# A change to a kernel

A Trainium2 kernel in raw Bass. Each change is traced through the code before it is run; then its result is given, and at the end why.

## The inputs

The reference program's inputs, by name, type and shape:

~~~text
x: float32 [8, 256, 256]
ctx_1024: float32 [8, 256, 256]
mask_BxSxS2_ik1: int32 [8, 256, 256]
L0_xattn_Wq: float32 [256, 256]
L0_xattn_bq: float32 [256]
L0_xattn_Wk: float32 [256, 256]
L0_xattn_bk: float32 [256]
L0_xattn_Wv: float32 [256, 256]
L0_xattn_bv: float32 [256]
L0_xattn_Wo: float32 [256, 256]
L0_xattn_bo: float32 [256]
L0_ffn_router_W: float32 [256, 8]
L0_ffn_router_b: float32 [8]
L0_ffn_W1: float32 [8, 256, 1024]
L0_ffn_b1: float32 [8, 1024]
L0_ffn_W2: float32 [8, 1024, 256]
L0_ffn_b2: float32 [8, 256]
L1_xattn_w_q: float32 [1024, 256]
L1_xattn_w_k: float32 [1024, 256]
L1_xattn_w_v: float32 [1024, 256]
L1_xattn_w_o: float32 [256, 1024]
L1_ffn_gate_w: float32 [8, 256]
L1_ffn_w1: float32 [8, 1024, 256]
L1_ffn_w2: float32 [8, 256, 1024]
L1_ffn_w3: float32 [8, 1024, 256]
L2_ffn_CB: float32 [256, 256]
L2_ffn_SCB: float32 [256]
L2_ffn_bias: float32 [256]
L3_xattn_Wq: float32 [256, 256]
L3_xattn_bq: float32 [256]
L3_xattn_Wk: float32 [256, 256]
L3_xattn_bk: float32 [256]
L3_xattn_Wv: float32 [256, 256]
L3_xattn_bv: float32 [256]
L3_ffn_w1: float32 [1024, 256]
L3_ffn_conv_w: float32 [1024, 1, 3]
L3_ffn_conv_b: float32 [1024]
L3_ffn_w2: float32 [256, 1024]
~~~

## The kernel

This version passes the check below. Parts that the changes do not touch are left out, as marked.

~~~python
from contextlib import ExitStack, contextmanager
import concourse.bass as bass
from concourse import mybir
F32 = mybir.dt.float32
F32R = mybir.dt.float32r
BF16 = mybir.dt.bfloat16
I32 = mybir.dt.int32
U32 = mybir.dt.uint32
ALU = mybir.AluOpType
ACT = mybir.ActivationFunctionType
AX = mybir.AxisListType
P = 128
B, S, D = 8, 256, 256
DK = D // P
TT = B * S // P
TB = S // P
H = 16
# ... lines 18 to 40 left out
def layer_norm(nc, top, tag, x, xt, ident, first=None, router=None):
    SLOTS = 2
    with top.stage() as ctx:
        def sb(name, shape, dt=F32):
            return ctx.enter_context(nc.sbuf_tensor(tag + name, shape, dt))
# ... lines 46 to 54 left out
        block = ctx.enter_context(nc.Block())
# ... lines 56 to 63 left out
        def _(dve):
# ... lines 65 to 70 left out
            dve.tensor_tensor(diff[:, :], stats[:, :, 1], stats[:, :, 4], ALU.subtract).then_inc(comb, 1)
# ... lines 72 to 92 left out
            for b in range(B):
                if b >= SLOTS and not router:
                    dve.wait_ge(transposed, b - SLOTS + 1)
                for t in range(b * TB, (b + 1) * TB):
                    dve.tensor_scalar(xn[:, t if router else t % (SLOTS * TB), :], x[:, t, :], mean[:, t:t + 1],
                                      rstd[:, t:t + 1], ALU.subtract, ALU.mult).then_inc(normed, 1)
        @block.tensor
        def _(pe):
# ... lines 101 to 119 left out
            if router:
                logits(B - 1).then_inc(logits_done, 1)
        @block.scalar
        def _(act):
            act.wait_ge(comb, 6)
            act.activation(root[:, :], vareps[:, :], ACT.Sqrt).then_inc(rooted, 1)
            for b in range(B):
                act.wait_ge(transposed, b + 1)
                act.activation(xt[:, :, b * S:(b + 1) * S], tp[:, b % SLOTS, :, :], ACT.Copy).then_inc(evacuated, 1)
# ... lines 129 to 132 left out
def attention0(nc, top, x, xt, io, consts):
    G, NG, W = 4, H // 4, 32
    U = H // 2
# ... lines 136 to 139 left out
    with top.stage() as ctx:
        def sb(name, shape, dt=F32):
            return ctx.enter_context(nc.sbuf_tensor("a0_" + name, shape, dt))
        wq, wk, wv = (sb(n, [P, DK, D]) for n in ("wq", "wk", "wv"))
# ... lines 144 to 153 left out
        V = sb("V", [P, 2, TB, H, W])
        top_s = sb("top_s", [P, TB, H])
        mpart, mrest = sb("mpart", [H, 3, S], BF16), sb("mrest", [H, S])
        pT = sb("pT", [P, 2, 2, TB, S])
# ... lines 158 to 160 left out
        ps = ctx.enter_context(nc.psum_tensor("a0_ps", [P, 8, 512], F32))
# ... lines 162 to 175 left out
        block = ctx.enter_context(nc.Block())
# ... lines 177 to 189 left out
        def _(sp):
            sp.sem_inc(stacked, 16)
            sp.sem_inc(mrow_landed, 16)
            def load(b, s):
                sp.wait_ge(v_proj, b + 1)
# ... lines 195 to 218 left out
            def feed(b, s):
                sp.wait_ge(pv_done, b * U + 2)
# ... lines 221 to 239 left out
        def _(pe):
            pe.sem_inc(v_proj, 2)
            pe.sem_inc(pv_done, 2)
# ... lines 243 to 245 left out
            def project(b, s, half, left=1):
                pe.wait_ge(ctx_in[s], half * 16 + 16)
                pe.wait_ge(norm_done, left)
                for n, (w, src, done) in enumerate(((wq, xt, q_proj), (wk, ctxT, k_proj))):
# ... lines 250 to 254 left out
                    mm.then_inc(done, 1)
# ... lines 256 to 260 left out
                mm.then_inc(v_proj, 1)
            def scores(b, s, before):
# ... lines 263 to 266 left out
                for u in range(U):
                    if u >= 2:
                        pe.wait_ge(max_done, b * U + (u - 1))
                    elif before is not None:
                        pe.wait_ge(exp_done, before * U + (U - 1 + u))
                    for j in range(2):
                        h, bank = 2 * u + j, ps[:, 2 * (u % 2) + j, :]
# ... lines 274 to 278 left out
                    mm.then_inc(s_ready, 1)
# ... lines 280 to 284 left out
            def weigh(b, s):
                pe.wait_ge(mrow_landed, (b + 1) * 48 + 16)
                pe.wait_ge(v_out, b + 1)
                for u in range(U + 1):
                    if u < U:
                        if u >= 2:
                            pe.wait_ge(exp_done, b * U + (u - 1))
                        else:
                            pe.wait_ge(max_done, b * U + (U - 1 + u))
                        for j in range(2):
                            h, bank = 2 * u + j, ps[:, 2 * (u % 2) + j, :]
# ... lines 296 to 301 left out
                    if u > 0:
                        m = u - 1
                        n, g0 = m // 2, 2 * (m % 2)
                        pe.wait_ge(exp_done, b * U + (m + 1))
# ... lines 306 to 311 left out
                        mm.then_inc(pv_done, 1)
# ... lines 313 to 317 left out
            def output(b):
# ... lines 319 to 324 left out
            def batch(b, s, half, last):
# ... lines 326 to 330 left out
                pe.wait_ge(v_out, b + 1 if last else b + 2)
                pe.wait_ge(lo_done, b * 2 + 2 if last else b * 2 + 4)
# ... lines 333 to 341 left out
        def _(pool):
# ... lines 343 to 350 left out
            def batch(b, s, half, last):
                if not last:
                    pool.wait_ge(pv_done, b * U + 2)
# ... lines 354 to 356 left out
        def _(act):
            act.wait_ge(weights, 16 * 7)
            def split(b, first=False):
# ... lines 360 to 362 left out
                for n, done in enumerate((q_proj, k_proj)):
                    act.wait_ge(done, b + 1)
# ... lines 365 to 368 left out
                for n in range(2):
                    act.wait_ge(rest_done, b * 2 + (n + 1))
                    act.activation(part[:, 1, n, :, :], rest[:, n, :, :], ACT.Copy).then_inc(mid_done, 1)
            def split_maxima(b):
                act.wait_ge(mt_ready, b + 1)
                act.wait_ge(mrow_landed, b * 48 + 16)
                act.mul(mpart[:, 0, :], ps[0:H, 4, 0:S], -1.0).then_inc(mhi_done, 1)
                act.wait_ge(mrest_done, b + 1)
                act.activation(mpart[:, 1, :], mrest[:, :], ACT.Copy).then_inc(mmid_done, 1)
            def batch(b, s, half, last):
                if not last:
                    split(b + 1)
                for u in range(U):
                    act.wait_ge(st_ready, b * U + (u + 1))
                    act.wait_ge(pv_done, b * U + (u + 1))
                    act.activation(pT[:, u % 2, :, :, :].rearrange("p j t n -> p j (t n)"),
                                   ps[:, 2 * (u % 2):2 * (u % 2) + 2, :], ACT.Exp,
                                   scale=float(D0) ** -0.5).then_inc(exp_done, 1)
                if not last:
# ... lines 388 to 392 left out
        def _(dve):
# ... lines 394 to 396 left out
            for s in range(2):
                dve.memset(V[:, s, :, :, :], 0.0).then_inc(ones_set, 1)
# ... lines 399 to 401 left out
            dve.memset(V[:, :, :, :, D0:D0 + 1].rearrange("p s t h w -> p (s t) h w"), 1.0).then_inc(ones_set, 1)
            dve.wait_ge(weights, 16 * 7)
            def prepare(b, s, half):
# ... lines 405 to 408 left out
                for n in range(2):
                    dve.wait_ge(hi_done, b * 2 + (n + 1))
                    for c in range(DK):
                        a = dve.scalar_tensor_tensor(out=rest[:, n, c, :], in0=ps[:, 6 + n, c * S:(c + 1) * S],
                                                     scalar=bqk[:, n, c:c + 1], in1=part[:, 0, n, c, :],
                                                     op0=ALU.add, op1=ALU.subtract)
                    a.then_inc(rest_done, 1)
                for n in range(2):
                    dve.wait_ge(mid_done, b * 2 + (n + 1))
                    dve.tensor_tensor(part[:, 2, n, :, :], rest[:, n, :, :], part[:, 1, n, :, :], ALU.subtract
                                      ).then_inc(lo_done, 1)
                dve.wait_ge(v_proj, b + 3)
                dve.wait_ge(ones_set, 5)
                dve.tensor_tensor(V[:, s, :, :, 0:D0], ps[:, 6, :].rearrange("p (t h w) -> p t h w", t=TB, h=H),
                                  bv[:, :].rearrange("p (h w) -> p h w", h=H).unsqueeze(1).to_broadcast([P, TB, H, D0]),
                                  ALU.add).then_inc(v_out, 1)
            def reciprocals(b):
                dve.wait_ge(sums_landed, b * (16 * G) + 16 * G)
                dve.reciprocal(recip[:, :], sums[:, :]).then_inc(recip_done, 1)
            def maxima(b, before):
                for u in range(U):
                    if u == 3 and before is not None:
                        reciprocals(before)
                    dve.wait_ge(s_ready, b * U + (u + 1))
                    dve.tensor_reduce(top_s[:, :, 2 * u:2 * u + 2].rearrange("p t j -> p j t"),
                                      ps[:, 2 * (u % 2):2 * (u % 2) + 2, :].rearrange("p j (t k) -> p j t k", t=TB),
                                      AX.X, ALU.max).then_inc(max_done, 1)
            def split_maxima(b):
                dve.wait_ge(mhi_done, b + 1)
                dve.scalar_tensor_tensor(out=mrest[:, :], in0=ps[0:H, 4, 0:S], scalar=-1.0, in1=mpart[:, 0, :],
                                         op0=ALU.mult, op1=ALU.subtract).then_inc(mrest_done, 1)
                dve.wait_ge(mmid_done, b + 1)
                dve.tensor_tensor(mpart[:, 2, :], mrest[:, :], mpart[:, 1, :], ALU.subtract).then_inc(mlo_done, 1)
            def batch(b, s, half, last):
                if not last:
                    dve.wait_ge(pv_done, b * U + 2)
                    prepare(b + 1, 1 - s, half)
                for c in range(2):
                    dve.wait_ge(pv_done, b * U + (4 * c + 6))
                    dve.wait_ge(l_ready, b * 2 + 1)
                    dve.tensor_copy(oraw[:, 2 * c:2 * c + 2, :].rearrange("p a n -> p (a n)"), ps[:, 4 + c, :]
                                    ).then_inc(o_out, 1)
                if last:
                    reciprocals(b)
                else:
                    maxima(b + 1, b)
                for c in range(2):
                    dve.wait_ge(l_ready, b * 2 + (c + 2))
                    dve.wait_ge(wo_ready, b + 1)
                    dve.tensor_tensor(onorm[:, 2 * c:2 * c + 2, :].rearrange("p a n -> p (a n)"),
                                      oraw[:, 2 * c:2 * c + 2, :].rearrange("p a n -> p (a n)"), ps[:, 6 + c, :],
                                      ALU.mult).then_inc(norm_done, 1)
                if not last:
                    split_maxima(b + 1)
                dve.wait_ge(wo_ready, b + 2)
                xs = x[:, bass.ds(b * TB, TB), :]
                dve.tensor_tensor(xs, ps[:, 5, :].rearrange("p (t d) -> p t d", t=TB), xs, ALU.add
                                  ).then_inc(resid_done, 1)
            prepare(0, 0, 0)
            maxima(0, None)
            split_maxima(0)
            every_batch(dve, batch)
# ... lines 471 to 479 stand in the diff
        high = [sb("w%s_high" % n, [P, DK, H * W], F32R) for n in "qkv"] + [sb("wo_high", [P, U, D], F32R)]
        low = [sb("w%s_low" % n, [P, DK, H * W], F32R) for n in "qkv"] + [sb("wo_low", [P, U, D], F32R)]
# ... lines 482 to 489 stand in the diff
        prob, pT = (work[:, i * 4 * TRI:(i + 1) * 4 * TRI].rearrange("p (s i n) -> p s i n", s=2, i=2)
                    for i in range(2))
        in_V = V[:, :, :, :].rearrange("p t h w -> p (t h w)")
        raw = [r.rearrange("p (a n) -> p a n", a=w.shape[1])
# ... lines 494 to 507 stand in the diff
        block = ctx.enter_context(nc.Block())
        def every_step(engine, step):
            for n in range(OUT):
                step(0, n)
            with engine.Fori(0, B // 2 - 1) as pair:
                for n in range(OUT, OUT + 2 * U):
                    step(pair, n)
            for n in range(OUT + (B - 2) * U, OUT + B * U):
                step(0, n)
        def is_unit(n):
            return 0 <= n < B * U
        def upto(pair, n, each=1, of=1):
            return pair * (2 * U // of * each) + (n + 1) * each
        @block.sync
        def _(sp):
# ... lines 523 to 525 left out
            for n, (name, w_in, before) in enumerate((("a1_wq", wq_in, None), ("a1_wk", wk_in, None),
                                                      ("a1_wv", wv_in, wq_split), ("a1_wo", wo_in, wk_split))):
                if before is not None:
                    sp.wait_ge(before, 1)
                sp.dma_start(raw[n], io[name].rearrange("k p n -> p k n")).then_inc(w_in, 16)
                if n < 2:
                    load(n, n)
            with sp.Fori(0, B // 2 - 1) as pair:
                for s in range(2):
                    sp.wait_ge(src_split, pair * 4 + (2 * s + 2))
                    load(pair * 2 + (2 + s), s)
        @block.tensor
        def _(pe):
            pe.sem_inc(wo_ready, 12)
            def three(out, left, right, start=True, stop=True):
                todo = [(a, b, c) for a, b in PASSES for c in range(len(left[0]))]
                for i, (a, b, c) in enumerate(todo):
                    mm = pe.matmul(out, left[a][c], right[b][c], start=start and i == 0,
                                   stop=stop and i == len(todo) - 1)
# ... lines 545 to 559 stand in the diff
                pe.wait_ge(o_low, upto(pair, m // U * U + c0 + 1))
                if m == 0:
                    pe.wait_ge(wo_split, 1)
                if m % U == 0:
                    pe.wait_ge(resid_done, 1 + upto(pair, m // U - 1, 1, U))
                for c in (c0, c0 + 1):
                    mm = three(ps[:, OB, t * S:(t + 1) * S],
                               [[a[:, m // U % 2 * U + c, t * P:(t + 1) * P]] for a in o], [[w[:, c, :]] for w in wo],
                               start=(c == 0), stop=(c == U - 1))
                mm.then_inc(wo_ready, 1)
# ... lines 570 to 578 stand in the diff
                                          consts["ident"][:, :])
# ... lines 580 to 596 stand in the diff
                if u % U == 0:
                    pe.wait_ge(src_split, upto(pair, u // U, 2, U))
# ... lines 599 to 625 stand in the diff
        @block.scalar
        def _(act):
            def split(pair, b):
# ... lines 629 to 635 stand in the diff
            split(0, 0)
            for n, (w_in, done) in ((1, (wk_in, wk_high)), (2, (wv_in, wv_high)), (3, (wo_in, wo_high))):
                act.wait_ge(w_in, 16)
                act.activation(high[n][:, :, :], raw[n], ACT.Copy).then_inc(done, 1)
            def turned(pair, u):
                act.wait_ge(t_ready, upto(pair, u))
                if u >= 2:
                    act.wait_ge(pv_done, upto(pair, u - 2))
                act.activation(pT[:, u % 2, 0, :], ps[:, TB_, 0:TRI], ACT.Copy).then_inc(t_out0, 1)
            def exps(pair, u):
                s = u % 2
                act.wait_ge(s_ready, upto(pair, u))
                act.wait_ge(bias_done, upto(pair, u))
                if u == 0:
                    act.wait_ge(wo_split, 1)
                if u >= 2:
                    act.wait_ge(t_ready, upto(pair, u - 2))
                    act.wait_ge(recip_done, upto(pair, u - 2))
# ... lines 654 to 689 stand in the diff
                    split(pair, (n + 6) // U)
            every_step(act, step)
# ... lines 692 to 700 stand in the diff
            dve.tensor_tensor(low[0][:, :, :], raw[0], high[0][:, :, :], ALU.subtract).then_inc(wq_split, 1)
            dve.wait_ge(wk_high, 1)
            dve.tensor_tensor(low[1][:, :, :], raw[1], high[1][:, :, :], ALU.subtract).then_inc(wk_split, 1)
            dve.wait_ge(wv_high, 1)
            dve.tensor_tensor(low[2][:, :, :], raw[2], high[2][:, :, :], ALU.subtract).then_inc(wv_split, 1)
            def out_parts(pair, u):
# ... lines 707 to 715 stand in the diff
                dve.tensor_tensor(xs, ps[:, OB, :].rearrange("p (t d) -> p t d", t=TB), xs, ALU.add
                                  ).then_inc(resid_done, 1)
            def turned(pair, u):
                dve.wait_ge(t_ready, upto(pair, u))
                if u >= 2:
                    dve.wait_ge(pv_done, upto(pair, u - 2))
                dve.tensor_copy(pT[:, u % 2, 1, :], ps[:, TB_ + 1, 0:TRI]).then_inc(t_out1, 1)
            def maxima(pair, u):
                s = u % 2
                dve.wait_ge(s_ready, upto(pair, u))
                if u >= 2:
# ... lines 727 to 743 stand in the diff
                if u >= 2:
                    dve.wait_ge(shares_done, upto(pair, u - 2, TB))
# ... lines 746 to 768 stand in the diff
                    parts(pair, n)
            every_step(dve, step)
        @block.gpsimd
        def _(pool):
            def split(pair, b):
                s = b % 2
                pool.wait_ge(src_high, upto(pair, b, 2, U))
                pool.tensor_tensor(src[:, s, 1, 1, :, :], ctx_raw[:, s, :, :], src[:, s, 1, 0, :, :], ALU.subtract
                                   ).then_inc(src_split, 1)
                pool.tensor_tensor(src[:, s, 0, 1, :, :], xt[:, :, bass.ds(pair * (2 * S) + b * S, S)],
                                   src[:, s, 0, 0, :, :], ALU.subtract).then_inc(src_split, 1)
            def shares(pair, u):
                s = u % 2
                pool.wait_ge(recip_done, upto(pair, u))
                for t in range(TB):
                    part = prob[:, s, :, t * P:(P if t == 0 else TRI)]
                    pool.tensor_tensor(part, part, recip[:, s, t, :].unsqueeze(2).to_broadcast([P, 2, P * (t + 1)]),
# ... lines 786 to 793 stand in the diff
                    pool.wait_ge(wo_high, 1)
                    pool.tensor_tensor(low[3][:, :, :], raw[3], high[3][:, :, :], ALU.subtract).then_inc(wo_split, 1)
            every_step(pool, step)
def chained(engine, sem):
    count = [0]
    def step(ins):
        count[0] += 1
        ins.then_inc(sem, 1)
        engine.wait_ge(sem, count[0])
    return step
def gates0(nc, top, logits, hot, weight, consts):
    with top.stage() as ctx:
        def sb(name, shape, dt=F32):
            return ctx.enter_context(nc.sbuf_tensor("g0_" + name, shape, dt))
        bias, rank = consts["rb0"], consts["rank"]
# ... lines 809 to 811 left out
        block = ctx.enter_context(nc.Block())
        def over_e(a):
            return a[:, :].unsqueeze(2).to_broadcast([P, TT, E])
        def over_t(a):
            return a[:, :].unsqueeze(1).to_broadcast([P, TT, E])
        @block.scalar
        def _(act):
            act.wait_ge(shifted, 1)
            act.activation(ex[:, :, :], lb[:, :, :], ACT.Exp).then_inc(exped, 1)
        @block.vector
        def _(dve):
            step = chained(dve, chain)
            step(dve.tensor_tensor(lb[:, :, :], logits[:, :, :], over_t(bias), ALU.add))
            step(dve.tensor_reduce(m[:, :], lb[:, :, :], AX.X, ALU.max))
            dve.tensor_tensor(lb[:, :, :], lb[:, :, :], over_e(m), ALU.subtract).then_inc(shifted, 1)
            dve.wait_ge(exped, 1)
            step(dve.tensor_reduce(s[:, :], ex[:, :, :], AX.X, ALU.add))
            step(dve.reciprocal(r[:, :], s[:, :]))
            step(dve.tensor_tensor(pr[:, :, :], ex[:, :, :], over_e(r), ALU.mult))
            step(dve.tensor_reduce(weight[:, :], pr[:, :, :], AX.X, ALU.max))
            step(dve.tensor_tensor(eq[:, :, :], pr[:, :, :], over_e(weight), ALU.is_equal))
            step(dve.tensor_tensor(eq[:, :, :], eq[:, :, :], over_t(rank), ALU.mult))
            step(dve.tensor_reduce(s[:, :], eq[:, :, :], AX.X, ALU.max))
            step(dve.tensor_tensor(hot[:, :, :], eq[:, :, :], over_e(s), ALU.is_equal))
def over_experts(a):
    return a[:, :].unsqueeze(2).to_broadcast([P, TT, E])
def gates1(nc, top, logits, hot1, hot2, m1, m2, consts):
    with top.stage() as ctx:
# ... lines 840 to 842 left out
        block = ctx.enter_context(nc.Block())
        @block.vector
        def _(dve):
            step = chained(dve, chain)
            def first_hot(out, values, largest):
                step(dve.tensor_tensor(out[:, :, :], values[:, :, :], over_experts(largest), ALU.is_equal))
                step(dve.tensor_tensor(out[:, :, :], out[:, :, :],
                                       consts["rank"][:, :].unsqueeze(1).to_broadcast([P, TT, E]), ALU.mult))
                step(dve.tensor_reduce(s[:, :], out[:, :, :], AX.X, ALU.max))
                step(dve.tensor_tensor(out[:, :, :], out[:, :, :], over_experts(s), ALU.is_equal))
            step(dve.tensor_reduce(m1[:, :], logits[:, :, :], AX.X, ALU.max))
# ... lines 854 to 856 left out
            step(dve.tensor_reduce(m2[:, :], rest[:, :, :], AX.X, ALU.max))
            first_hot(hot2, rest, m2)
def shares1(nc, top, logits, hot1, m1, m2, r1, r2, ctx):
    def sb(name):
        return ctx.enter_context(nc.sbuf_tensor("s1_" + name, [P, TT, E], F32))
# ... lines 862 to 864 left out
    def scalar_work(act):
        act.wait_ge(shifted, 1)
        act.activation(ex1[:, :, :], t1[:, :, :], ACT.Exp).then_inc(exped, 1)
        act.activation(ex2[:, :, :], t2[:, :, :], ACT.Exp).then_inc(exped, 1)
    def vector_work(dve):
        step = chained(dve, chain)
        def share(r, m, ex, dropped):
            step(dve.tensor_tensor(keep[:, :, :], ab[:, :, :], over_experts(m), ALU.max))
            step(dve.tensor_scalar(keep[:, :, :], keep[:, :, :], 0.02, None, ALU.mult))
            step(dve.tensor_tensor(rest[:, :, :], over_experts(m), logits[:, :, :], ALU.subtract))
            step(dve.tensor_tensor(keep[:, :, :], rest[:, :, :], keep[:, :, :], ALU.is_le))
            if dropped is not None:
                step(dve.tensor_tensor(rest[:, :, :], keep[:, :, :], dropped[:, :, :], ALU.mult))
                step(dve.tensor_tensor(keep[:, :, :], keep[:, :, :], rest[:, :, :], ALU.subtract))
            step(dve.tensor_tensor(keep[:, :, :], keep[:, :, :], ex[:, :, :], ALU.mult))
            step(dve.tensor_reduce(s[:, :], keep[:, :, :], AX.X, ALU.add))
            step(dve.reciprocal(r[:, :], s[:, :]))
        step(dve.tensor_tensor(t1[:, :, :], logits[:, :, :], over_experts(m1), ALU.subtract))
# ... lines 883 to 890 left out
def dispatch(nc, top, tag, xn, hots, dest, table, NT, xs, consts, meanwhile=None):
    with top.stage() as ctx:
        def sb(name, shape, dt=F32):
            return ctx.enter_context(nc.sbuf_tensor(tag + name, shape, dt))
# ... lines 895 to 907 left out
        block = ctx.enter_context(nc.Block())
# ... lines 909 to 974 left out
def expert_tiles(nc, top, tag, xs, ys, table, NT, io, consts, gated):
# ... lines 976 to 978 left out
    with top.stage() as ctx:
        def sb(name, shape, dt=F32):
            return ctx.enter_context(nc.sbuf_tensor(tag + name, shape, dt))
# ... lines 982 to 992 left out
        py = ctx.enter_context(nc.psum_tensor(tag + "py", [P, 2, 512], F32))
# ... lines 994 to 998 left out
        block = ctx.enter_context(nc.Block())
# ... lines 1000 to 1013 left out
        def _(sp):
# ... lines 1015 to 1017 left out
            def load(i, s, half):
                sp.wait_ge(turned, i + 1)
                sp.dma_start(xg[:, s, :], xs[bass.ds(i * P, P), :]).then_inc(x_ready[s], 16)
                sp.wait_ge(turned, i + 2)
# ... lines 1022 to 1036 left out
        def _(pe):
            pe.sem_inc(turned, 2)
            pe.sem_inc(y_ready, 2)
            def turn(i, s, half):
# ... lines 1041 to 1044 left out
                mm.then_inc(turned, 1)
# ... lines 1046 to 1069 left out
        def _(act):
# ... lines 1071 to 1074 left out
            def turn_out(i, s, half):
                act.wait_ge(turned, i + 3)
# ... lines 1077 to 1139 left out
        block = ctx.enter_context(nc.Block())
# ... lines 1141 to 1158 left out
def linear_attention(nc, top, x, xt, io):
    with top.stage() as ctx:
        def sb(name, shape, dt=F32):
            return ctx.enter_context(nc.sbuf_tensor("a2_" + name, shape, dt))
# ... lines 1163 to 1168 left out
        block = ctx.enter_context(nc.Block())
        @block.sync
        def _(sp):
            with sp.Fori(0, B // 2) as pair:
                for s, sem in enumerate((loaded0, loaded1)):
# ... lines 1174 to 1183 left out
        def _(pe):
            pe.sem_inc(o_ready, 2)
            pe.sem_inc(kv_ready, 2)
            with pe.Fori(0, B // 2) as pair:
                for s, sem in enumerate((loaded0, loaded1)):
# ... lines 1189 to 1222 left out
def scaled_linear(nc, top, x, xt, io):
    with top.stage() as ctx:
        def sb(name, shape, dt=F32):
            return ctx.enter_context(nc.sbuf_tensor("f2_" + name, shape, dt))
# ... lines 1227 to 1233 left out
        block = ctx.enter_context(nc.Block())
# ... lines 1235 to 1260 left out
        def _(dve):
# ... lines 1262 to 1267 left out
            with dve.Fori(0, B // 2) as pair:
                for s in range(2):
# ... lines 1270 to 1272 left out
                    dve.tensor_tensor(o1[:, s, :, :], po[:, s, :, :],
                                      scale[:, :].unsqueeze(1).to_broadcast([P, TB, D]), ALU.mult).then_inc(o1_done, 1)
                    dve.wait_ge(o1_done, b + 3)
                    dve.wait_ge(resid_done, b + 1)
                    dve.tensor_tensor(o2[:, s, :, :], o1[:, s, :, :],
                                      bias[:, :].unsqueeze(1).to_broadcast([P, TB, D]), ALU.add).then_inc(o2_done, 1)
# ... lines 1279 to 1281 left out
def attention3(nc, top, x, xt, io, consts):
    with top.stage() as ctx:
        def sb(name, shape, dt=F32):
            return ctx.enter_context(nc.sbuf_tensor("a3_" + name, shape, dt))
        wq, wk, wv = (sb(n, [P, DK, D]) for n in ("wq", "wk", "wv"))
# ... lines 1287 to 1290 left out
        V = sb("V", [P, TB, D])
        top_s, shift, l, rl = (sb(n, [P, TB]) for n in ("top_s", "shift", "l", "rl"))
        pr, pT = sb("pr", [P, TB, S]), sb("pT", [P, TB, S])
        bank = [ctx.enter_context(nc.psum_tensor(f"a3_{n}", [P, 2, S], F32)) for n in ("q", "k", "v", "s", "t", "o")]
# ... lines 1295 to 1300 left out
        block = ctx.enter_context(nc.Block())
        @block.sync
        def _(sp):
# ... lines 1304 to 1307 left out
            with sp.Fori(0, B) as b:
                sp.wait_ge(v_proj, b + 1)
# ... lines 1310 to 1316 left out
        def _(pe):
            pe.sem_inc(v_proj, 1)
            pe.wait_ge(weights, 16 * 6)
            def queries_keys(b):
# ... lines 1321 to 1324 left out
                mm.then_inc(q_proj, 1)
# ... lines 1326 to 1330 left out
                mm.then_inc(k_proj, 1)
            def values(b):
                pe.wait_ge(v_out, b + 1)
# ... lines 1334 to 1337 left out
                mm.then_inc(v_proj, 1)
            def batch(b, last):
                pe.wait_ge(q_out, 2 * b + 2)
                pe.wait_ge(k_out, 2 * b + 2)
                pe.wait_ge(exp_done, 2 * b + 1)
# ... lines 1343 to 1346 left out
                mm.then_inc(s_ready, 1)
                if not last:
                    queries_keys(b + 1)
                pe.wait_ge(exp_done, 2 * b + 3)
                pe.wait_ge(t_out, b + 1)
# ... lines 1352 to 1358 left out
                pe.wait_ge(t_out, b + 2)
                pe.wait_ge(v_out, b + 2)
# ... lines 1361 to 1370 left out
        def _(act):
            act.sem_inc(exp_done, 1)
            act.wait_ge(weights, 16 * 6)
            def queries(b):
                act.wait_ge(q_proj, b + 1)
                for n in range(DK):
                    act.activation(qT[:, n, :], pq[:, n, :], ACT.Identity, bias=bq[:, n:n + 1]).then_inc(q_out, 1)
            def batch(b, last):
                act.wait_ge(shift_done, b + 1)
                act.wait_ge(l_done, b + 1)
                for q in range(TB):
                    act.activation(pr[:, q, :], pS[:, q, :], ACT.Exp, bias=shift[:, q:q + 1],
                                   scale=float(D) ** -0.5, accum_out=l[:, q:q + 1]).then_inc(exp_done, 1)
# ... lines 1384 to 1388 left out
        def _(dve):
            for sem in (v_out, t_out, resid_done, o_ready, l_done):
                dve.sem_inc(sem, 1)
            dve.wait_ge(weights, 16 * 6)
            def keys(b):
                dve.wait_ge(k_proj, b + 1)
                for n in range(DK):
                    dve.tensor_scalar(kT[:, n, :], pk[:, n, :], bk[:, n:n + 1], None, ALU.add).then_inc(k_out, 1)
            def values(b):
                dve.wait_ge(v_proj, b + 2)
                dve.wait_ge(o_ready, b + 1)
                dve.tensor_tensor(V[:, :, :], pv[:, :, :], bv[:, :].unsqueeze(1).to_broadcast([P, TB, D]), ALU.add
                                  ).then_inc(v_out, 1)
            def batch(b, last):
                dve.wait_ge(s_ready, b + 1)
                dve.tensor_reduce(top_s[:, :], pS[:, :, :], AX.X, ALU.max).then_inc(max_done, 1)
                dve.wait_ge(max_done, b + 1)
                dve.tensor_scalar(shift[:, :], top_s[:, :], -float(D) ** -0.5, None, ALU.mult).then_inc(shift_done, 1)
# ... lines 1407 to 1410 left out
                dve.tensor_copy(pT[:, :, :], pt[:, :, :]).then_inc(t_out, 1)
                dve.wait_ge(exp_done, 2 * b + 3)
# ... lines 1413 to 1424 left out
def bit_ffn(nc, top, x, ident, io, consts, out):
    BANKS = 3
    with top.stage() as ctx:
        def sb(name, shape, dt=F32):
            return ctx.enter_context(nc.sbuf_tensor("f3_" + name, shape, dt))
# ... lines 1430 to 1459 left out
        block = ctx.enter_context(nc.Block())
# ... lines 1461 to 1470 left out
        def upto(pair, i, of=1):
            return pair * (2 * of) + (i + 1)
        @block.sync
        def _(sp):
# ... lines 1475 to 1484 left out
            sp.wait_ge(stored, 16 * B)
        @block.vector
        def _(dve):
            dve.memset(magic[:, :], MAGIC).then_inc(magic_set, 1)
            for i, part in enumerate((xh, xl)):
                for end in (0, S + 1):
                    dve.tensor_scalar(part[:, :, :, end:end + 1],
                                      consts["ones"][:, 0:2 * DK].rearrange("p (s k) -> p s k", k=DK).unsqueeze(3),
                                      0.0, None, ALU.mult).then_inc(pads_set, 1)
# ... lines 1494 to 1523 left out
            def norm(pair, b, t):
# ... lines 1525 to 1527 left out
                dve.tensor_scalar(xn[:, t, :], x[:, row, :], mean[:, bass.ds(row, 1)], rstd[:, bass.ds(row, 1)],
                                  ALU.subtract, ALU.mult).then_inc(xn_done, 1)
# ... lines 1530 to 1594 left out
            def step(pair, n):
                new, turn, hid, end, last = (is_batch(n - i) for i in range(5))
# ... lines 1597 to 1615 left out
        def _(act):
# ... lines 1617 to 1629 left out
            def high_part(pair, b):
# ... lines 1631 to 1633 left out
                act.activation(xh[:, b % 2, :, 1:S + 1], px[:, :, :], ACT.Copy).then_inc(x_high, 1)
# ... lines 1635 to 1649 left out
            def turned_back(pair, b, t):
# ... lines 1651 to 1654 left out
                act.activation(sqT[:, t, :, :], pb[:, :, :], ACT.Copy).then_inc(sqT_out, 1)
            def step(pair, n):
                new, turn, hid, end, last = (is_batch(n - i) for i in range(5))
# ... lines 1658 to 1694 left out
        def _(pe):
            pe.wait_ge(asum_done, 2)
            pe.matmul(po[:, 0:2], consts["ones"][:, :], asum[:, :], start=True, stop=True).then_inc(sum_ready, 1)
# ... lines 1698 to 1705 left out
            def hidden(pair, b, f):
                if f == 0:
                    pe.wait_ge(x_low, upto(pair, b))
                    if b == 0:
                        pe.wait_ge(w1_ready, 1)
                        pe.wait_ge(pads_set, 4)
# ... lines 1712 to 1745 left out
            def step(pair, n):
                new, turn, hid, end, last = (is_batch(n - i) for i in range(5))
# ... lines 1748 to 1763 left out
def build(nc, io, out, sublayers=8, first=0):
    with ExitStack() as top:
        def sb(name, shape, dt=F32):
            return top.enter_context(nc.sbuf_tensor(name, shape, dt))
# ... lines 1768 to 1776 left out
        ident, identb = sb("ident", [P, P]), sb("identb", [P, P], BF16)
# ... lines 1778 to 1780 left out
        trif, tri = sb("trif", [P, 2, P]), sb("tri", [P, 2, P], BF16)
# ... lines 1782 to 1784 left out
        consts = {"ident": ident, "identb": identb, "ones": ones, "tri": tri, "zeros": zeros, "thr": thr,
                  "index": index, "rank": rank, "below": below, "rb0": rb0}
        with nc.Block() as block:
            @block.sync
            def _(sp):
                sp.dma_start(ident[:, :], io["ident"]).then_inc(consts_loaded, 16)
                sp.dma_start(trif[:, :, :], io["tri"].rearrange("t p n -> p t n")).then_inc(consts_loaded, 16)
# ... lines 1792 to 1801 left out
            def _(dve):
# ... lines 1803 to 1805 left out
                dve.tensor_copy(identb[:, :], ident[:, :]).then_inc(consts_made, 1)
                dve.tensor_scalar(tri[:, :, :], trif[:, :, :], NEG, None, ALU.mult).then_inc(consts_made, 1)
# ... lines 1808 to 1905 left out
~~~

## The check

Each version is built for the chip and then run in the instruction-level simulator with its race detector on. The run must end, and the outputs must be finite and agree with the reference within bounds. A version can fail by a data race, a semaphore race, a deadlock, NaN or inf, wrong values, a read of memory that it has not written, or a refusal by the build. The simulator fills memory that was never written with NaN and refuses most reads of bytes that still belong to an earlier tile. The race detector takes semaphore waits and drains, with what follows from them, as order. Queue order serves between TensorE's matmuls and transposes, except in the row-tile case below; on another engine it does not order a compute instruction's write after an earlier compute instruction's read, whatever the distance. It also counts as data races, when nothing orders them, two engines on one PSUM bank and 32-partition quadrant, reads included; two matmuls from different row tiles of one tiling mode into one bank and quadrant; and two Pool instructions in which different Q7 cores both read or both write the same 16 partitions, the cores being counted from each operand's start partition. A wait on an engine's compute instruction covers its earlier compute instructions. Most reads of SBUF or PSUM bytes last written under another tensor's name are refused, padding included.

## Change 1, to the kernel above

~~~diff
--- before.py
+++ after.py
@@ -471,9 +471,9 @@
 def attention1(nc, top, x, xt, io, consts):
     U, W = H // 2, D1
     TRI = S + P
-    SCORE, TURN, VALUE, OUT = 2, 4, 5, 10
+    SCORE, SHARE, TURN, VALUE, OUT = 2, 3, 4, 5, 10
     PASSES = ((0, 0), (1, 0), (0, 1))
-    QB, KB, SB, TB_, VB, OB = 0, 1, 2, 4, 6, 7
+    QK, OB, SB, TB_ = 0, 1, 2, 6
     with top.stage() as ctx:
         def sb(name, shape, dt=F32):
             return ctx.enter_context(nc.sbuf_tensor("a1_" + name, shape, dt))
@@ -482,8 +482,7 @@
         wq, wk, wv, wo = ((h[:, :, :], l[:, :, :]) for h, l in zip(high, low))
         ctx_raw = sb("ctx_raw", [P, 2, DK, S])
         src = sb("src", [P, 2, 2, 2, DK, S], F32R)
-        q = sb("q", [P, 2, 2, 2, S], F32R)
-        k = sb("k", [P, 2, 2, S], F32R)
+        qk = sb("qk", [P, 2, 2, 2, S], F32R)
         V = sb("V", [P, TB, H, W])
         work = sb("work", [P, 2 * 2 * 2 * TRI])
         top_s, bias, total, recip = (sb(n, [P, 2, TB, 2]) for n in ("top_s", "bias", "total", "recip"))
@@ -494,14 +493,15 @@
                for r, w in zip((in_V, work[:, 0:DK * H * W]) * 2, high)]
         o = [sb("o_" + n, [P, 2 * U, S], F32R) for n in ("high", "low")]
         ps = ctx.enter_context(nc.psum_tensor("a1_ps", [P, 8, 512], F32))
+        o_ps = ps[:, TB_:TB_ + 2, TRI:TRI + P]
         (wq_in, wk_in, wv_in, wo_in, wq_high, wk_high, wv_high, wo_high, wq_split, wk_split, wv_split, wo_split,
-         pads_set, ctx_in0, ctx_in1, src_high, src_split, q_proj, k_proj, v_proj, q_high, k_high, q_low, k_low,
+         ctx_in0, ctx_in1, src_high, src_split, qk_proj, v_proj, qk_high, qk_low,
          v_out, s_ready, max_done, bias_done, exp_done, recip_done, shares_done, t_ready, t_out0, t_out1, pv_done,
          o_high, o_low, wo_ready, resid_done) = (
              top.semaphore("a1_" + n) for n in (
                  "wq_in", "wk_in", "wv_in", "wo_in", "wq_high", "wk_high", "wv_high", "wo_high", "wq_split",
-                 "wk_split", "wv_split", "wo_split", "pads_set", "ctx_in0", "ctx_in1", "src_high", "src_split",
-                 "q_proj", "k_proj", "v_proj", "q_high", "k_high", "q_low", "k_low", "v_out", "s_ready",
+                 "wk_split", "wv_split", "wo_split", "ctx_in0", "ctx_in1", "src_high", "src_split",
+                 "qk_proj", "v_proj", "qk_high", "qk_low", "v_out", "s_ready",
                  "max_done", "bias_done", "exp_done", "recip_done", "shares_done", "t_ready", "t_out0", "t_out1",
                  "pv_done", "o_high", "o_low", "wo_ready", "resid_done"))
         ctx_in = (ctx_in0, ctx_in1)
@@ -545,15 +545,15 @@
                 return mm
             def values(pair, u):
                 h, s = u % U * 2, u % 2
-                pe.wait_ge(t_out0, upto(pair, u))
-                pe.wait_ge(t_out1, upto(pair, u))
+                last = B * U - 1
+                for t_out in (t_out0, t_out1):
+                    pe.wait_ge(t_out, upto(pair, min(u + 1, last)))
                 pe.wait_ge(v_out, upto(pair, u // 4, 2, 4))
-                if u >= 1:
-                    pe.wait_ge(o_low, upto(pair, u - 1))
-                for c in range(TB):
+                for c, block in ((0, 0), (0, 1), (1, 1)):
                     for i in range(2):
-                        mm = pe.matmul(ps[i * W:(i + 1) * W, VB, c * P:S], V[:, c, h + i, :],
-                                       pT[:, s, i, c * S:(S if c == 0 else TRI)], start=(c == 0), stop=(c == TB - 1))
+                        mm = pe.matmul(o_ps[i * W:(i + 1) * W, block, :], V[:, c, h + i, :],
+                                       pT[:, s, i, (c + block) * P:(c + block + 1) * P],
+                                       start=(c == 0), stop=(c == block))
                 mm.then_inc(pv_done, 1)
             def output(pair, m):
                 t, c0 = m // 4 % TB, m % 4 * 2
@@ -570,9 +570,11 @@
             def turn(pair, u):
                 s = u % 2
                 pe.wait_ge(shares_done, upto(pair, u, TB))
-                if u >= 1:
-                    pe.wait_ge(t_out0, upto(pair, u - 1))
-                    pe.wait_ge(t_out1, upto(pair, u - 1))
+                if u >= 2:
+                    pe.wait_ge(o_low, upto(pair, u - 2))
+                elif u == 1:
+                    pe.wait_ge(t_out0, 1)
+                    pe.wait_ge(t_out1, 1)
                 for i in range(2):
                     for n in range(3):
                         mm = pe.transpose(ps[:, TB_ + i, n * P:(n + 1) * P], prob[:, s, i, n * P:(n + 1) * P],
@@ -580,17 +582,23 @@
                 mm.then_inc(t_ready, 1)
             def scores(pair, u):
                 s = u % 2
-                pe.wait_ge(q_low, upto(pair, u, 2))
-                pe.wait_ge(k_low, upto(pair, u))
-                if u >= 1:
-                    pe.wait_ge(exp_done, upto(pair, u - 1, 4))
+                if u >= 2:
+                    pe.wait_ge(exp_done, upto(pair, u - 2, 4))
+                if u % 4 == 0:
+                    pe.wait_ge(v_out, upto(pair, u // 4, 2, 4))
                 for i in range(2):
                     for t in range(TB):
-                        three(ps[:, SB + i, t * S:(t + 1) * S], [[q[:, s, i, a, t * P:(t + 1) * P]] for a in range(2)],
-                              [[k[:, s, a, :]] for a in range(2)], stop=False)
                         diagonal = t * (S + P)
-                        mm = pe.matmul(ps[:, SB + i, diagonal:diagonal + P], consts["identb"][:, :],
-                                       consts["tri"][:, 0, :], start=False, stop=True)
+                        pe.matmul(ps[:, SB + 2 * s + i, diagonal:diagonal + P], consts["identb"][:, :],
+                                  consts["tri"][:, 0, :], start=(t == 0), stop=False, skip_group_check=True)
+                pe.wait_ge(qk_low, upto(pair, u))
+                for t in range(TB):
+                    for n, (a, b) in enumerate(PASSES):
+                        for i in range(2):
+                            r = slice(i * W, (i + 1) * W)
+                            mm = pe.matmul(ps[:, SB + 2 * s + i, t * S:(t + 1) * S],
+                                           qk[r, s, a, 0, t * P:(t + 1) * P], qk[r, s, b, 1, :], start=False, stop=(n == len(PASSES) - 1),
+                                           skip_group_check=True)
                 mm.then_inc(s_ready, 1)
             def project(pair, u):
                 slot, c0 = u // U % 2, u % U
@@ -599,27 +607,27 @@
                 if u == 0:
                     pe.wait_ge(wq_split, 1)
                     pe.wait_ge(wk_split, 1)
-                elif u % 4 == 1:
-                    pe.wait_ge(v_out, upto(pair, u // 4, 2, 4))
                 else:
-                    pe.wait_ge(q_low, upto(pair, u - 1, 2))
-                    pe.wait_ge(k_low, upto(pair, u - 1))
-                for bank, w, which, done in ((QB, wq, 0, q_proj), (KB, wk, 1, k_proj)):
-                    three(ps[:, bank, 0:S], [[a[:, c, c0 * P:(c0 + 1) * P] for c in range(DK)] for a in w],
-                          [[src[:, slot, which, a, c, :] for c in range(DK)] for a in range(2)]).then_inc(done, 1)
+                    pe.wait_ge(qk_low, upto(pair, u - 1))
+                for which, w in enumerate((wq, wk)):
+                    mm = three(ps[:, QK, which * S:(which + 1) * S],
+                               [[a[:, c, c0 * P:(c0 + 1) * P] for c in range(DK)] for a in w],
+                               [[src[:, slot, which, a, c, :] for c in range(DK)] for a in range(2)])
+                mm.then_inc(qk_proj, 1)
             def project_values(pair, u):
                 slot, half = u // U % 2, u // 4 % 2
-                pe.wait_ge(q_low, upto(pair, u - 1, 2))
-                pe.wait_ge(k_low, upto(pair, u - 1))
+                if u >= 3:
+                    pe.wait_ge(exp_done, upto(pair, u - 3, 4))
                 if u == 1:
                     pe.wait_ge(wv_split, 1)
                 for t in range(TB):
-                    three(ps[:, t, :],
+                    three(ps[:, SB + t, :],
                           [[src[:, slot, 1, a, c, t * P:(t + 1) * P] for c in range(DK)] for a in range(2)],
                           [[w[:, c, half * 512:(half + 1) * 512] for c in range(DK)] for w in wv]
                           ).then_inc(v_proj, 1)
             def step(pair, n):
-                for behind, work in ((VALUE, values), (TURN, turn), (SCORE, scores), (0, project_values), (OUT, output), (0, project)):
+                for behind, work in ((TURN, turn), (SCORE, scores), (0, project_values), (VALUE, values), (OUT, output),
+                                     (0, project)):
                     if is_unit(n - behind) and (work is not project_values or n % 4 == 1):
                         work(pair, n - behind)
             every_step(pe, step)
@@ -629,7 +637,7 @@
                 s = b % 2
                 act.wait_ge(ctx_in[s], pair * 16 + (b // 2 + 1) * 16)
                 if b >= 2:
-                    act.wait_ge(k_proj, upto(pair, (b - 1) * U - 1))
+                    act.wait_ge(qk_proj, upto(pair, (b - 1) * U - 1))
                 act.activation(src[:, s, 1, 0, :, :], ctx_raw[:, s, :, :], ACT.Copy).then_inc(src_high, 1)
                 act.activation(src[:, s, 0, 0, :, :], xt[:, :, bass.ds(pair * (2 * S) + b * S, S)], ACT.Copy
                                ).then_inc(src_high, 1)
@@ -654,36 +662,31 @@
                 for i in range(2):
                     for t in range(TB):
                         act.activation(prob[:, s, i, t * P:(P if t == 0 else TRI)],
-                                       ps[:, SB + i, t * S:(t * S + P * (t + 1))], ACT.Exp,
+                                       ps[:, SB + 2 * s + i, t * S:(t * S + P * (t + 1))], ACT.Exp,
                                        bias=bias[:, s, t, i:i + 1], scale=float(D1) ** -0.5,
                                        accum_out=total[:, s, t, i:i + 1]).then_inc(exp_done, 1)
             def value_half(pair, u):
                 act.wait_ge(v_proj, pair * (8 * 1) + (u // 4 * 2 + 1))
                 if u == 1:
                     act.wait_ge(wv_split, 1)
-                if u >= 5:
-                    act.wait_ge(pv_done, upto(pair, u - 5 - (u % 4 - 1)))
+                if u >= 9:
+                    act.wait_ge(pv_done, upto(pair, u - 6))
                 act.activation(V[:, 0, 8 * (u // 4 % 2):8 * (u // 4 % 2) + 8, :],
-                               ps[:, 0, :].rearrange("p (h w) -> p h w", w=W), ACT.Copy).then_inc(v_out, 1)
+                               ps[:, SB, :].rearrange("p (h w) -> p h w", w=W), ACT.Copy).then_inc(v_out, 1)
             def parts(pair, u):
                 s = u % 2
-                act.wait_ge(q_proj, upto(pair, u))
-                if u == 0:
-                    act.wait_ge(pads_set, 1)
+                act.wait_ge(qk_proj, upto(pair, u))
                 if u >= 2:
                     act.wait_ge(s_ready, upto(pair, u - 2))
-                for i in range(2):
-                    r = slice(i * W, (i + 1) * W)
-                    act.activation(q[r, s, i, 0, :], ps[r, QB, 0:S], ACT.Copy).then_inc(q_high, 1)
-                act.wait_ge(k_proj, upto(pair, u))
-                act.activation(k[:, s, 0, :], ps[:, KB, 0:S], ACT.Copy).then_inc(k_high, 1)
+                act.activation(qk[:, s, 0, :, :].rearrange("p a n -> p (a n)"), ps[:, QK, :], ACT.Copy
+                               ).then_inc(qk_high, 1)
             def step(pair, n):
                 if is_unit(n - TURN):
                     turned(pair, n - TURN)
+                if is_unit(n - SCORE):
+                    exps(pair, n - SCORE)
                 if is_unit(n) and n % 4 == 1:
                     value_half(pair, n)
-                if is_unit(n - SCORE):
-                    exps(pair, n - SCORE)
                 if is_unit(n):
                     parts(pair, n)
                 if n % U == 2 and is_unit(n + 6):
@@ -692,9 +695,6 @@
         @block.vector
         def _(dve):
             dve.sem_inc(resid_done, 1)
-            dve.tensor_scalar(q[:, :, :, :, :].rearrange("p s i a (t n) -> p (s i a t) n", n=P),
-                              consts["ident"][:, :].unsqueeze(1).to_broadcast([P, 8 * TB, P]), 0.0, None, ALU.mult
-                              ).then_inc(pads_set, 1)
             dve.wait_ge(wq_in, 16)
             dve.tensor_copy(high[0][:, :, :], raw[0]).then_inc(wq_high, 1)
             dve.wait_ge(wq_high, 1)
@@ -707,9 +707,10 @@
                 s, before = u % (2 * U), u - 2 * U
                 dve.wait_ge(pv_done, upto(pair, u))
                 dve.wait_ge(wo_ready, 12 + upto(pair, before // U * U + 4 + before % U // 2))
-                dve.tensor_copy(o[0][:, s, :], ps[:, VB, 0:S]).then_inc(o_high, 1)
+                dve.tensor_copy(o[0][:, s, :].rearrange("p (t n) -> p t n", n=P), o_ps).then_inc(o_high, 1)
                 dve.wait_ge(o_high, upto(pair, u))
-                dve.tensor_tensor(o[1][:, s, :], ps[:, VB, 0:S], o[0][:, s, :], ALU.subtract).then_inc(o_low, 1)
+                dve.tensor_tensor(o[1][:, s, :].rearrange("p (t n) -> p t n", n=P), o_ps,
+                                  o[0][:, s, :].rearrange("p (t n) -> p t n", n=P), ALU.subtract).then_inc(o_low, 1)
             def residual(pair, u):
                 dve.wait_ge(wo_ready, 12 + upto(pair, u))
                 xs = x[:, bass.ds(pair * (2 * TB) + u // U * TB, TB), :]
@@ -727,17 +728,17 @@
                     dve.wait_ge(bias_done, upto(pair, u - 2))
                     dve.wait_ge(exp_done, upto(pair, u - 2, 4))
                 for t in range(TB):
-                    dve.tensor_reduce(top_s[:, s, t, :], ps[:, SB:SB + 2, t * S:t * S + P * (t + 1)], AX.X, ALU.max
+                    dve.tensor_reduce(top_s[:, s, t, :], ps[:, SB + 2 * s:SB + 2 * s + 2, t * S:t * S + P * (t + 1)], AX.X, ALU.max
                                       ).then_inc(max_done, 1)
                 dve.wait_ge(max_done, upto(pair, u, 2))
                 dve.tensor_scalar(bias[:, s, :, :], top_s[:, s, :, :], -float(D1) ** -0.5, None, ALU.mult
                                   ).then_inc(bias_done, 1)
             def value_half(pair, u):
                 dve.wait_ge(v_proj, upto(pair, u // 4, 2, 4))
-                if u >= 5:
-                    dve.wait_ge(pv_done, upto(pair, u - 5 - (u % 4 - 1)))
+                if u >= 9:
+                    dve.wait_ge(pv_done, upto(pair, u - 6))
                 dve.tensor_copy(V[:, 1, 8 * (u // 4 % 2):8 * (u // 4 % 2) + 8, :],
-                                ps[:, 1, :].rearrange("p (h w) -> p h w", w=W)).then_inc(v_out, 1)
+                                ps[:, SB + 1, :].rearrange("p (h w) -> p h w", w=W)).then_inc(v_out, 1)
             def reciprocals(pair, u):
                 s = u % 2
                 dve.wait_ge(exp_done, upto(pair, u, 4))
@@ -746,23 +747,20 @@
                 dve.reciprocal(recip[:, s, :, :], total[:, s, :, :]).then_inc(recip_done, 1)
             def parts(pair, u):
                 s = u % 2
-                dve.wait_ge(q_high, upto(pair, u, 2))
-                for i in range(2):
-                    r = slice(i * W, (i + 1) * W)
-                    dve.tensor_tensor(q[r, s, i, 1, :], ps[r, QB, 0:S], q[r, s, i, 0, :], ALU.subtract
-                                      ).then_inc(q_low, 1)
-                dve.wait_ge(k_high, upto(pair, u))
-                dve.tensor_tensor(k[:, s, 1, :], ps[:, KB, 0:S], k[:, s, 0, :], ALU.subtract).then_inc(k_low, 1)
+                dve.wait_ge(qk_high, upto(pair, u))
+                dve.tensor_tensor(qk[:, s, 1, :, :].rearrange("p a n -> p (a n)"), ps[:, QK, :],
+                                  qk[:, s, 0, :, :].rearrange("p a n -> p (a n)"), ALU.subtract).then_inc(qk_low, 1)
             def step(pair, n):
+                if is_unit(n - TURN):
+                    turned(pair, n - TURN)
+                if is_unit(n - SHARE):
+                    reciprocals(pair, n - SHARE)
+                if is_unit(n - SCORE):
+                    maxima(pair, n - SCORE)
                 if is_unit(n - VALUE):
                     out_parts(pair, n - VALUE)
-                if is_unit(n - TURN):
-                    turned(pair, n - TURN)
                 if is_unit(n) and n % 4 == 1:
                     value_half(pair, n)
-                if is_unit(n - SCORE):
-                    maxima(pair, n - SCORE)
-                    reciprocals(pair, n - SCORE)
                 if is_unit(n - OUT) and (n - OUT) % U == U - 1:
                     residual(pair, n - OUT)
                 if is_unit(n):
@@ -786,8 +784,8 @@
                                        ALU.mult).then_inc(shares_done, 1)
             split(0, 0)
             def step(pair, n):
-                if is_unit(n - SCORE):
-                    shares(pair, n - SCORE)
+                if is_unit(n - SHARE):
+                    shares(pair, n - SHARE)
                 if n % U == 2 and is_unit(n + 6):
                     split(pair, (n + 6) // U)
                 if n == 1:
~~~

### Trace

1. Hunks in order.
- Constants: SHARE=3 is added; banks become QK=0, OB=1, SB=2 (2..5), TB_=6 (6, 7). VB is gone.
- `q` and `k` merge into `qk` [P,2,2,2,S]. `o_ps` names columns 384:512 of banks 6 and 7. Semaphores become `qk_proj`, `qk_high`, `qk_low`; `pads_set` goes.
- `values`: writes `o_ps`, waits `t_out` of u+1 (clamped), drops its `o_low` wait.
- `turn`: waits `o_low` of u-2.
- `scores`: mask first, then 64-row matmuls into banks 2+2s+i.
- `project` uses bank 0; `project_values` uses banks 2, 3. The PE step is reordered.
- ACT: split, exps, value_half, parts, step order.
- DVE: the `tensor_scalar` that set q to 0.0 gone, out_parts, maxima, value_half, parts, step order.
- Pool: shares move one step later.

2. Do the masks and scores accumulate correctly? With `start=(t == 0)` the t=0 mask clears the bits of its bank and writes columns 0:128. The t=1 mask, without start, writes 384:512 where bits are clear, so it overwrites. The score matmuls then run with `start=False`: columns 0:128 and 384:512 add, the others overwrite at n=0 and add at n=1, 2. This is the rule on the Trainium skill's "PSUM — Partial Sum Buffer" page. Row slices 0:64 (i=0) and 64:128 (i=1) go to banks 2+2s and 3+2s, so the two row tiles never share a bank. The mask uses all 128 rows, another tiling mode. Closed.

3. Banks 2..5. Scores(u) overwrites banks of u-2; `pe.wait_ge(exp_done, upto(pair, u - 2, 4))` covers ACT's reads, and exps waits `bias_done`, which follows the maxima. project_values at n=9 writes banks 2, 3, last used by scores(6): `exp_done` of u-3=6 is waited for. Scores(8) at n=10 then waits `v_out` upto(2)=6, both halves evacuated. At n=1 nothing precedes; scores(0) at n=2 waits `v_out` 2. Closed.

4. Bank 0 and `qk`. ACT parts waits `qk_proj` and, for slot reuse, `s_ready` of u-2. DVE waits `qk_high` before it reads bank 0 and `qk[:, s, 0]`. project(u) waits `qk_low` of u-1. All 128 partitions of both halves are written before scores waits `qk_low` u. The source refill, `qk_proj` upto((b-1)*U-1), gives 8 for b=2; project(7) follows project_values(5) on PE, so slot 0 has been read. Closed.

5. V refill. value_half(9) overwrites heads of units 0..3 and waits `pv_done` upto(3)=4; value_half(13) waits for unit 7. Both match the last readers. `wv_split` precedes the first use. Closed.

6. Deadlock question from the new orders. PE step n runs turn(n-4), scores(n-2), project_values(n), values(n-5), output(n-10), project(n). values(n-5) needs `t_out` of n-4, made by turned(n-4), the first item of ACT's and DVE's step n, after turn(n-4). exps(n-2) needs `recip_done` of n-4, made in DVE step n-1, and `t_ready` of n-4, issued earlier in PE's step. reciprocals(n-3) needs `exp_done` made in ACT step n-1. shares(n-3) needs that reciprocal; turn(n-4) needs shares from Pool step n-1. value_half(n) waits project_values(n), whose `exp_done` of n-3 was made in ACT step n-1. No cycle appears.

7. Values arithmetic. Triples (0,0), (0,1), (1,1) read pT blocks 0, 1, 2, which are keys 0 × queries 0, keys 0 × queries 1, keys 1 × queries 1. Block 0 has one matmul (start and stop); block 1 starts at c=0 and adds at c=1. i=0 and i=1 write different quadrants, so the second start does not clear the first group's bits. The start clears bits in bank 6 or 7, not the transposes' data, and nothing accumulates on the transposes. Closed.

8. Banks 6 and 7 carry transposes and outputs together. Who orders the steady state, at n=20? PE turn(16) waits `o_low` of 14, so DVE has finished reading outputs 14. values(15) then waits `t_out0` and `t_out1` of 16, so ACT and DVE have finished reading the transposes. DVE out_parts(15) waits `pv_done` of 15, which comes after ACT's turned(16) through the same wait. So ACT and DVE do not read bank 6 together. Protection of outputs(u-1) from values(u) comes only through turn(u+1), whose wait is `o_low` of (u+1)-2 = u-1.

9. First trips. values(0) at n=5 has no earlier output. turn(1) waits both `t_out` at 1. values(1) at n=6 follows turn(2), which waits `o_low` 1. Inside the Fori, n=10..25, every values(u) also has its turn(u+1) ahead of it. Closed there.

10. Last trip. The tail runs n=58..73 with pair 0 and B*U=64. values(63) runs at n=68. There `is_unit(n - TURN)` is is_unit(64), false, so no turn(64) exists. `upto(pair, min(u + 1, last))` is clamped to unit 63, count 64, and the `o_low` wait has been removed from `values`. What else could order it after DVE's out_parts(62)?
- turn(63) at n=67 waited only `o_low` of 61, count 62.
- values(62) at n=67 waits `t_out` 64 and `v_out` 32.
- output(57) at n=67: c0=57%4*2=2, so it waits `o_low` of 56+3=59, count 60. Its `resid_done` wait applies only when m%8=0.
- At n=68, scores(66), project_values and project do not exist, and output(58) comes after values.
- values(63) waits `t_out0`, `t_out1` at 64 and `v_out` 32, all already met at values(62).

11. Could DVE's own order supply it through `t_out1`? DVE at n=67 runs turned(63) first, which gives `t_out1`=64, and out_parts(62) later in the same step. So that increment precedes the reads. ACT's turned(63) waits `t_ready` and `pv_done` of 61, never `o_low` of 62. No path leads from out_parts(62) to values(63).

12. The accesses collide. out_parts(62) starts after `pv_done` 63 and reads `o_ps` twice: the copy to `o[0][:, s, :]` and, after its own semaphore, the subtraction. PE after values(62) has only two short accumulations of output(57) before `pe.matmul(o_ps[i * W:(i + 1) * W, block, :], ...)` for unit 63 writes the same columns of banks 6 and 7. PE writes and VectorE reads on one bank and quadrant are unordered, which the PSUM page calls a collision.

13. Remaining places. `recip` reuse waits `shares_done` of u-2, `total` reuse waits `recip_done` of u-2, and prob reuse waits `t_ready` of u-2. The reshaped `qk` and `o` views keep element counts (512 and 256). Operands are SBUF or PSUM on engines that may use them.

14. Weighing. The steady pipeline is consistent, and no build fault or cycle was found. One fault is certain in the dependency graph: the last values call lost its `o_low` wait and has no later turn to supply it. The forecast is a data race on banks 6 and 7 between values(63) on PE and out_parts(62) on DVE, in the tail of attention1.

Verdict before the run: it fails with a data race (chance of passing: 5 in 100).

### Result

The version failed with a data race.

~~~text
PsumBankConflict: PSUM bank conflict (core 0): DVE READ(a1_ps) and the earlier PE WRITE(a1_ps) both use PSUM bank 6, partitions 0-31, and nothing orders them: the earlier instruction is PE instruction #5295 and engine DVE is only synchronized with PE instructions through #5288.
Prior Instruction I-5980 :  PE Matmult wait:S[a1_v_out]>=32 out=[dt.float32@a1_ps_set+3456:[[4096, 64], [1, 128]]] in=[dt.float32@a1_work_set+2304:[[3072, 128], [1, 128]], dt.float32@a1_V_set+896:[[2048, 128], [1, 64]]] start_tensor_calc=True stop_tensor_calc=True tile_size=(128, 64) tile_position=(0, 0) 
Current Instruction I-7417 : DVE TensorCopy wait:S[a1_wo_ready]>=60 out=[dt.float32r@a1_o_high_set+3584:[[4096, 128], [1, 256]]] in=[dt.float32@a1_ps_set+3456:[[4096, 128], [512, 2], [1, 128]]]  update:S[a1_o_high]++1
~~~

## Trying a fix

Steps 10 and 12 found it: PE #5295 is unit 63's first `values` matmul, while the DVE copy at `a1_wo_ready` 60 is `out_parts(62)`, and order stops at #5288. The repair must supply the missing `o_low` wait, only where no later `turn` exists.

~~~diff
--- before.py
+++ after.py
@@ -549,4 +549,6 @@
                 for t_out in (t_out0, t_out1):
                     pe.wait_ge(t_out, upto(pair, min(u + 1, last)))
+                if u == last:
+                    pe.wait_ge(o_low, upto(pair, u - 1))
                 pe.wait_ge(v_out, upto(pair, u // 4, 2, 4))
                 for c, block in ((0, 0), (0, 1), (1, 1)):
~~~

The new wait needs `o_low` at 63, which follows both reads of `o_ps` in `out_parts(62)`. On PE those wait for `pv_done` 63 and `wo_ready` 60, both issued earlier there, and the second also for DVE's own `o_high` 63, so no cycle arises. Every earlier unit already has the wait through `turn(u+1)`. The remaining risk is a fault in a later part or a numerical one that the race hid; the printed counts show none. Chance of passing: 90 in 100.

The patched version passed the check.

The pass confirms that the added wait closes the reported conflict; the patched version was not run on a chip. It cures the fault: unit 63 now waits for `o_low` 63, after both reads in `out_parts(62)`. Earlier units keep their order unchanged. Among them unit 0 does not have the wait that the try gives to every earlier unit: `turn(1)` waits for `t_out0` and `t_out1` but not for `o_low`, and `values(0)` needs no `o_low` wait because no outputs precede it. It gives up only the overlap of `values(63)` with those reads, and every line of the change stays.

## Why change 1 failed

The rule is on the Trainium skill's PSUM page: two engines on one bank and 32-partition quadrant need an order. Before the change, `pe.wait_ge(o_low, upto(pair, u - 1))` in `values` supplied it for every unit from 1 on, the last included. A chip is exposed too (not run): values(63) may overwrite unit 62's outputs before DVE has read them, and an overlap raises `PSUM_COLLISION`.

The trace in hindsight. The forecast was right. Step 10 decided it, step 11 ruled out DVE's own order, and step 12 named the pair that the message then reported.

Recounted and holding: the tail n=58..73, values(63) at n=68, `o_low` 62 at turn(63), `o_low` 60 at output(57), `pv_done` 63 for out_parts(62), and the `v_out`, `pv_done` and `qk_proj` counts of steps 3 to 5.

Step 8 is false in one word: the protection of outputs(u-1) does not come "only" through turn(u+1). DVE issues out_parts(u-1) in step u+4 and turned(u+1) in step u+5, so the wait for `t_out1` of u+1 covers it too. The clamp takes that cover away from values(63), as step 11 shows, so the forecast stands.

The patched version differs from the failing one only by this wait, so its pass settles, for the checker, the doubts on banks 2..5, `qk`, V reuse, the mask accumulation and a cycle.

To carry over. When a wait is dropped because the next pipelined unit's instruction waits in its place, walk the last unit, where that instruction is not issued, and check whether a clamped index, or any other wait, still supplies the order.
